# A change to a kernel

A Trainium2 kernel in raw Bass. Each change is traced through the code before it is run; then its result is given, and at the end why.

## The inputs

From the reference program:

~~~python
kernel_name = 'mk_flamingo_gated_d4_seqx_r8_3b4ec9'
~~~

The reference program's inputs, by name, type and shape:

~~~text
x: float32 [4, 512, 128]
ctx_1024: float32 [4, 77, 128]
mask_Bx1xSxS2_ff0: float32 [4, 1, 512, 77]
mask_1x1xSxS2_ik1: int32 [1, 1, 512, 77]
mask_Bx1x1xS2_fk0: float32 [4, 1, 1, 77]
g_xattn: float32 [4]
g_ffn: float32 [4]
L0_xattn_Wq: float32 [128, 128]
L0_xattn_bq: float32 [128]
L0_xattn_Wk: float32 [128, 128]
L0_xattn_bk: float32 [128]
L0_xattn_Wv: float32 [128, 128]
L0_xattn_bv: float32 [128]
L0_xattn_Wo: float32 [128, 128]
L0_xattn_bo: float32 [128]
L0_ffn_w_gate: float32 [352, 128]
L0_ffn_w_up: float32 [352, 128]
L0_ffn_w_down: float32 [128, 352]
L1_xattn_wo_w: float32 [128, 128]
L1_xattn_wo_b: float32 [128]
L1_ffn_router_w: float32 [8, 128]
L1_ffn_router_b: float32 [8]
L1_ffn_w1: float32 [8, 128, 512]
L1_ffn_b1: float32 [8, 512]
L1_ffn_w2: float32 [8, 512, 128]
L1_ffn_b2: float32 [8, 128]
L1_ffn_gamma: float32 [128]
L1_ffn_beta: float32 [128]
L2_xattn_Wq: float32 [8, 8]
L2_xattn_Wk: float32 [8, 8]
L2_xattn_Wv: float32 [8, 8]
L2_xattn_Wo: float32 [128, 128]
L2_xattn_bo: float32 [128]
L2_ffn_weight: float32 [128, 128]
L2_ffn_bias: float32 [128]
L3_xattn_WQ: float32 [128, 128]
L3_xattn_WK: float32 [128, 128]
L3_xattn_WV: float32 [128, 128]
L3_xattn_WO: float32 [128, 128]
L3_ffn_router_w: float32 [16, 128]
L3_ffn_bias: float32 [16]
L3_ffn_gate_w: float32 [16, 128, 128]
L3_ffn_up_w: float32 [16, 128, 128]
L3_ffn_down_w: float32 [16, 128, 128]
L3_ffn_sh_gate_w: float32 [128, 256]
L3_ffn_sh_up_w: float32 [128, 256]
L3_ffn_sh_down_w: float32 [256, 128]
~~~

## The kernel

This version passes the check below. Parts that the changes do not touch are left out, as marked.

~~~python
from contextlib import ExitStack
import numpy as np
import concourse.bass as bass
from concourse import mybir
F32 = mybir.dt.float32
F32R = mybir.dt.float32r
BF16 = mybir.dt.bfloat16
I32 = mybir.dt.int32
ALU = mybir.AluOpType
ACT = mybir.ActivationFunctionType
AX_X = mybir.AxisListType.X
B, S, D = 4, 512, 128
K = 77
H, DH = 16, 8
P = 128
TPB = S // P
T = B * TPB
L = 4
N = L * B
G = 4
HG = H // G
GK = HG * K
FI = 352
FQ = [(0, 128), (128, 128), (256, 96)]
F1 = 512
NE = 16
NG, EPG, TKG, TOPK = 4, 4, 2, 4
NX = NE + 2
CH = [(0, 110), (110, 88), (198, 110)]
RUNS = [(0, 0, 77, 0, 0), (1, 0, 33, 0, 77), (1, 33, 77, 1, 0), (2, 0, 44, 1, 44), (2, 44, 77, 2, 0), (3, 0, 77, 2, 33)]
NCH = 3 * G
VC = 18
NV = 4 * G
PAIRS = [(0, 0), (0, 1), (1, 1), (1, 2)]
ORDER = [(2 * f + i, j) for f in range(2) for i, j in ((0, 0), (0, 1), (1, 0), (1, 1), (0, 2), (1, 2))]
QUADS = [((0, 0, 0), (0, 1, 1), (1, 0, 0), (1, 1, 1)), ((0, 0, 1), (0, 1, 2), (1, 0, 1), (1, 1, 2))]
PTR = 8
def pos_of(g, j): return ORDER.index((g, j))
HEADS = (1, 2, 3)
def units_of(l, k, c):
    if l in HEADS and k == -1:
        return [(1, u) for u in range(3 * c - 24, min(3 * c - 21, 10))] if c >= 8 else []
    if k == -1 and c > 5:
        return [(1, u) for u in (range(2) if c == 6 else range(2 * c - 14, 2 * c - 12) if c > 7 else ())]
    first = 10 if k == 0 else 0
    return [(k + 1, u) for u in range(first + 3 * c, min(first + 3 * c + 3, 4 * TPB))] if 0 <= k + 1 < B else []
def quads_with(q): return 4 * (q // NCH) + 2 * (q % NCH // 6) + (1 if q % NCH % 6 in (0, 2) else 2)
KS = 98
SHARED = [NE, NE + 1]
STEPS = [(b, e) for b in (0, 1) for e in SHARED] + [(b, e) for b in (0, 1) for e in range(NE)] \
    + [(b, e) for b in (2, 3) for e in SHARED + list(range(NE))]
# ... lines 52 to 65 stand in the diff
def up_bank(n): return 2 + (n + 2) % 3
def sum_bank(b): return 5 + b % 2
EPS = 1e-5
EXP_BITS = 0x7F800000
RSQRT_GUESS = float(0x5F3759DF)
SCALE = [8.0 ** -0.5, 1.0, 128.0 ** -0.5, 8.0 ** -0.5]
R_BV, R_BO0, R_BO1, R_B2, R_GAM, R_BET, R_BO2, R_FB2 = range(8)
def program(nc, a, out):
    with ExitStack() as ctx:
        def sb(name, shape, dt=F32):
            return ctx.enter_context(nc.sbuf_tensor(name, shape, dt))
        def sem(name):
            return ctx.enter_context(nc.semaphore(name))
        ps = ctx.enter_context(nc.psum_tensor("ps", [P, 8, 512], F32))
        x = sb("x", [P, T, D])
        xn = sb("xn", [P, T, D])
        xnT = sb("xnT", [P, B, S])
        ident = sb("ident", [P, P])
        identb = sb("identb", [P, P], BF16)
        wp = sb("wp", [P, 11, P])
        cst = sb("cst", [P, 97])
        headsel, groupsel, pick = cst[:, 0:16], cst[:, 16:20], cst[:, 20:21]
        bq, bk, b1 = cst[:, 21:25], cst[:, 25:29], cst[:, 29:33]
        l2rep = cst[:, 33:57].rearrange("p (w e) -> p w e", w=3)
        gates, wr, rbias = cst[:, 57:65], cst[:, 65:81], cst[:, 81:97]
        l2w = sb("l2w", [P, 3, P])
        rows = sb("rows", [P, 8, D])
        tg = sb("tg", [P, 8])
        ctxT = sb("ctxT", [P, B * K])
        with ExitStack() as lent:
            kcH = lent.enter_context(nc.sbuf_tensor("kcH", [P, L, B * K], F32R))
            kcL = lent.enter_context(nc.sbuf_tensor("kcL", [P, L, B * K], F32R))
        dwH = sb("dwH", [P, NX, P], F32R)
        sb("gap0", [P, 160])
        with ExitStack() as lent:
            vs = lent.enter_context(nc.sbuf_tensor("vs", [K, N, D], F32))
            m2T = lent.enter_context(nc.sbuf_tensor("m2T", [P, S], BF16))
        with ExitStack() as lent:
            dwS = lent.enter_context(nc.sbuf_tensor("dwS", [P, NX, P], F32))
        dwL = sb("dwL", [P, NX, P], F32R)
        m3f = sb("m3f", [P, B, K])
        m3h = sb("m3h", [P, B, K], F32R)
        repb = sb("repb", [P, GK], BF16)
        yb = sb("yb", [P, TPB, D])
        st = sb("st", [P, T, 6])
        mv = sb("mv", [P, T, 2])
        var = sb("var", [P, T])
        nhv = sb("nhv", [P, T])
        nt = sb("nt", [P, T])
        rs = sb("rs", [P, T])
        rd = sb("rd", [P, T])
        nsh = sb("nsh", [P, T])
        kmH = sb("kmH", [P, 2, GK], F32R)
        kmL = sb("kmL", [P, 2, GK], F32R)
        hiT = sb("hiT", [P, 2, S], F32R)
        loT = sb("loT", [P, 2, S], F32R)
        mraw = sb("mraw", [P, 2, TPB, H])
        mhl = sb("mhl", [P, G, 2, HG, TPB])
        mT = sb("mT", [P, 2, P], F32R)
        o_sb = sb("o_sb", [P, 2, S])
        rden = sb("rden", [P, 2, 4 * TPB, 2])
        att = sb("att", [P, TPB, D])
        attT = sb("attT", [P, S])
        qw = sb("qw", [P, 2, S])
        qs = sb("qs", [P, 2, 44])
        qs2 = sb("qs2", [P, 2, 2, 32])
        hscale = sb("hscale", [P, 2, 44])
        am = sb("am", [P, 16])
        w8 = sb("w8", [P, P])
        w8b = sb("w8b", [P, P], BF16)
        w8T = sb("w8T", [P, P], BF16)
        x8b = sb("x8b", [P, TPB, D], BF16)
        x8T = sb("x8T", [P, 2, S], BF16)
        y8 = sb("y8", [P, TPB, D], BF16)
# ... lines 140 to 213 left out
        stats_ready, xn_ready, rstd_ready, xT_ps, xT_ready = [sem(n) for n in (
            "stats_ready", "xn_ready", "rstd_ready", "xT_ps", "xT_ready")]
# ... lines 216 to 242 left out
        LN_ORDER = [(n, b) for n in range(4) for b in range(B)] \
# ... lines 244 to 246 left out
        SHIFTED = [(n, b) for n in (1, 2) for b in range(B)] + LN_ORDER[4 * B:6 * B] + [(7, b) for b in range(B)]
        BY_POOL = [m for m in LN_ORDER if m not in OWN]
        def shift_count(m): return [k for k in SHIFTED if (k in OWN) == (m in OWN)].index(m) + 1
# ... lines 250 to 258 left out
            def link(ins):
                n[0] += 1
                ins.then_inc(chain, 1)
                eng.wait_ge(chain, n[0])
            return link
        T_LN = [0, 2, 3, 4, 6, 7]
        def nT(t, b): return 4 * T_LN.index(t) + b
# ... lines 266 to 272 left out
        def values_out(eng, l):
# ... lines 274 to 277 left out
            for h, k0, k1, j, r0 in RUNS:
                m, c = PAIRS.index((h // 2, j)), h % 2 * DH
# ... lines 280 to 296 left out
        def _(sp):
# ... lines 298 to 341 left out
                             x[:, b * TPB:(b + 1) * TPB, :]).then_inc(stored, 16)
            def next_mask(i):
                if i >= 1:
                    sp.wait_ge(m1_taken, i)
                if i == 0:
                    sp.dma_start(m1s[:, 0:GK], a["rep"]).then_inc(ld_m1, 16)
                elif i <= B:
                    sp.dma_start(m1s[0:K, :], a["m1T"][i - 1]).then_inc(ld_m1, 16)
                else:
                    sp.dma_start(m1s[0:K, :].bitcast(I32), a["m2T"]).then_inc(ld_m1, 16)
            sp.wait_ge(const_set, 3)
            next_mask(0)
            def key_constants(r, done):
                sp.dma_start(KG[96:P, r, :, :].rearrange("p g k -> p (g k)").bitcast(F32), kst).then_inc(done, 16)
            keys_out(0)
            sp.wait_ge(ld_neg, 16)
            key_constants(0, neg_first)
            keys_out(1)
            keys_in(0)
            queries_in(0)
            key_constants(1, neg_in)
            key_constants(2, neg_in)
            keys_in(1)
            queries_in(1)
            ffn0_weights()
            maxima_in(sp, 0, (0, 1))
            values_in(0)
            values_in(1)
            keys_out(2)
            keys_in(2)
            values_in(2)
            sp.dma_start(m3f[:, :, :], a["m3"].partition_broadcast(P)).then_inc(ld_const, 16)
            sp.dma_start(repb[:, :], a["repb"]).then_inc(ld_const, 16)
            sp.dma_start(w1s[:, :], a["w1"]).then_inc(ld_ffn1, 16)
            sp.dma_start(w2s[:, :, :], a["w2"].rearrange("(c p) d -> p c d", p=P)).then_inc(ld_ffn1, 16)
            sp.dma_start(w8[:, :], a["w8"]).then_inc(ld_ffn1, 16)
            for l in range(L):
                for k in range(-2, B):
                    if k + 2 < B and l * B + k + 2 >= 2:
                        queries_in(l * B + k + 2)
                    if l == 0 and k in (-1, 1, 3):
                        next_mask((k + 3) // 2)
                    if 0 <= k + 1 < B and l * B + k + 1 > 0:
                        maxima_in(sp, l * B + k + 1, range(G))
                    if l == 1 and k in (-1, 1):
                        next_mask(4 + (k + 1) // 2)
                    if l == 2 and k == -1:
                        sp.wait_ge(f1_ps, B)
                        sp.dma_start(mst[:, :, :], a["moe_gate"]).then_inc(ld_moe, 16)
                        sp.dma_start(low[:, :, :], a["low"].partition_broadcast(P)).then_inc(ld_moe, 16)
                    if l == 2 and k == 1:
                        sp.wait_ge(moe_lo, 1)
                        sp.dma_start(mst[:, :, :], a["moe_up"]).then_inc(ld_moe, 16)
                    if k >= 0 and l * B + k + 3 < N:
                        keys_out(l * B + k + 3)
                        keys_in(l * B + k + 3)
                    if k == 0 and l + 1 < L:
                        sp.dma_start(v_parts[l + 1], a["vn"].unsqueeze(1).to_broadcast([P, B, NV * VC])).then_inc(v_fill[l + 1], 16)
                    if k == 1 and l + 1 < L:
                        values_out(sp, l + 1)
                    if k >= 0 and l * B + k + 3 < N:
                        values_in(l * B + k + 3)
                    if l == 3 and k == 0:
                        sp.dma_start(dwS[:, :, :], a["moe_down"]).then_inc(ld_down, 16)
            def weights_in(b, e):
                k = b * NE + e
                if e == 0:
                    sp.wait_ge(cT_ready, b + 1)
                    sp.dma_start(c_parts[b].rearrange("e (t p) -> t e p", p=P), cT[:, b % 2, :]).then_inc(c_out[b], 16)
                    sp.wait_ge(c_out[b], 16)
                if k >= CRING:
                    sp.wait_ge(sc_done, k - CRING + 1)
                else:
                    sp.wait_ge(st_ps, NCH * N)
                sp.dma_start(cb[:, k % CRING, :], c_parts[b, e].partition_broadcast(P)).then_inc(cb_in[k % CRING], 16)
# ... lines 417 to 423 stand in the diff
        @block.gpsimd
        def _(pool):
            link = linker(pool, pool_chain)
            pool.memset(wst[:, 0:2, 2, :], 0.0).then_inc(const_set, 1)
            pool.memset(m1s[:, :], 0.0).then_inc(const_set, 1)
            pool.memset(PT[:, :, :], 0.0).then_inc(const_set, 1)
            pool.wait_ge(const_set, 3)
            pool.memset(QG[96:P, 2, :, :].bitcast(F32), 1.0).then_inc(const_set, 1)
            pool.wait_ge(const_set, 4)
            def key_rows(n):
                l, b = n // B, n % B
                pool.wait_ge(k_lo, l + 1)
                if n >= 2:
                    pool.wait_ge(k_out[n % 2], 32 * (n // 2))
                for dst, src in ((kmH, kcH), (kmL, kcL)):
                    last = pool.tensor_tensor(
                        dst[:, n % 2, :].rearrange("p (h k) -> p h k", k=K),
                        src[:, l, b * K:(b + 1) * K].bitcast(F32).unsqueeze(1).to_broadcast([P, HG, K]),
                        groupsel[:, :].unsqueeze(2).to_broadcast([P, HG, K]), ALU.mult)
                last.then_inc(km_ready, 1)
            def split_maxima(n):
                pool.wait_ge(max_done, 4 * TPB * (n + 1))
                if n >= 1:
                    pool.wait_ge(mT_ps, n)
                m = mraw[:, n % 2, :, :].rearrange("p i (g h) -> p g h i", h=HG)
                link(pool.tensor_copy(mhl[:, :, 0, :, :].bitcast(F32R), m))
                pool.tensor_tensor(mhl[:, :, 1, :, :].bitcast(F32R), m, mhl[:, :, 0, :, :], ALU.subtract).then_inc(m_split, 1)
            def mask_parts(i):
                pool.wait_ge(ld_m1, 16 * (i + 1))
                if i == 0:
                    pool.tensor_copy(rep[:, :], m1s[:, 0:GK]).then_inc(m1_taken, 1)
                elif i <= B:
                    hi, lo = m1_of(i - 1)
                    link(pool.tensor_copy(hi[:, (i - 1) % 2, :], m1s[:, :]))
                    pool.tensor_tensor(lo[:, (i - 1) % 2, :], m1s[:, :], hi[:, (i - 1) % 2, :].bitcast(F32), ALU.subtract).then_inc(m1_taken, 1)
                else:
                    pool.tensor_scalar(m2T[:, :], m1s[:, :].bitcast(I32), 0.0, -1e20, ALU.is_equal, ALU.mult).then_inc(m1_taken, 1)
            def last_masks():
                pool.wait_ge(ld_const, 48)
                link(pool.tensor_scalar(m3f[:, :, :], m3f[:, :, :], -1e9 / SCALE[3], None, ALU.mult))
                link(pool.tensor_copy(m3h[:, :, :], m3f[:, :, :]))
                link(pool.tensor_scalar(m3h[:, :, :], m3h[:, :, :].bitcast(F32), pick[:, 0:1], None, ALU.mult))
                pool.tensor_tensor(m3f[:, :, :], m3f[:, :, :], m3h[:, :, :].bitcast(F32), ALU.subtract).then_inc(m3_scaled, 1)
                pool.wait_ge(m3_scaled, 1)
            def mask_rows(n):
                pool.wait_ge(st_ps, NCH * (n - 2))
                pool.wait_ge(rstd_ready, ln_count[0])
                pool.wait_ge(m_split, n - 1)
                pool.tensor_copy(KG[96:98, n % 3, :, :].rearrange("p g (h k) -> p (g h) k", k=K),
                                 m3f[96:98, n % B, :].unsqueeze(1).to_broadcast([2, H, K])).then_inc(m3_rows, 1)
                pool.wait_ge(m3_rows, n - 3 * B + 1)
            def split_experts(hi, lo, n):
                pool.wait_ge(ld_moe, 16 * (2 + n))
                pool.tensor_copy(hi[:, :, :], mst[:, :, :]).then_inc(moe_split, 1)
                pool.wait_ge(moe_split, n + 1)
                pool.tensor_tensor(lo[:, :, :], mst[:, :, :], hi[:, :, :].bitcast(F32),
                                   ALU.subtract).then_inc(moe_lo, 1)
            def split_down(j):
                if j == 0:
                    pool.wait_ge(ld_down, 16)
                    pool.wait_ge(km_ready, N)
                s = slice(6 * j, 6 * j + 6)
                pool.tensor_copy(dwH[:, s, :], dwS[:, s, :]).then_inc(dw_hi, 1)
                pool.wait_ge(dw_hi, j + 1)
                pool.tensor_tensor(dwL[:, s, :], dwS[:, s, :], dwH[:, s, :].bitcast(F32), ALU.subtract).then_inc(dw_lo, 1)
            ln_count = [0]
            def refine(m, nb=1):
                b = m[1]
                s = slice(b * TPB, (b + nb) * TPB)
                v, t, y = nhv[:, s], nt[:, s], rs[:, s]
                ln_count[0] += nb
                pool.wait_ge(stats_ready, LN_ORDER.index(m) + nb)
                for step in range(3):
                    link(pool.tensor_tensor(t, v, y, ALU.mult))
                    link(pool.tensor_tensor(t, t, y, ALU.mult))
                    link(pool.tensor_scalar(t, t, 1.5, None, ALU.add))
                    ins = pool.tensor_tensor(y, y, t, ALU.mult)
# ... lines 501 to 506 stand in the diff
                pool.wait_ge(rstd_ready, BY_POOL.index(m) + 1)
                link(pool.tensor_tensor(nsh[:, s], mv[:, s, 0], rs[:, s], ALU.mult))
                pool.tensor_scalar(nsh[:, s], nsh[:, s], -1.0, None, ALU.mult).then_inc(nsh_ready, 1)
            def work_of(j):
                v, nb = job_of(j)
                w = [qw[:, i, 0:nb * 16].rearrange("p (b e) -> p b e", e=16) for i in range(2)]
                s = [qs2[:, j % 2, i, 0:nb].unsqueeze(2).to_broadcast([P, nb, 16]) for i in range(2)]
                return v, w, s
            def quantise_begun(j):
                v, w, s = work_of(j)
                pool.wait_ge(z_scales, j + 1)
                if j >= 1:
                    wait_job(pool, j - 1)
                pool.tensor_tensor(w[0], v, s[1], ALU.mult).then_inc(z_scaled, 1)
            def quantise_ended(j):
                v, w, s = work_of(j)
                pool.wait_ge(z_steps, j + 1)
                link(pool.tensor_tensor(w[0], w[0], w[1], ALU.add))
                link(pool.tensor_tensor(w[0], w[0], w[1], ALU.subtract))
                pool.tensor_tensor(v, w[0], s[0], ALU.mult).then_inc(wq_ready if j < 3 else xq_done, 1)
            def multiply(j):
                h = fh[:, j % 3, :, :].rearrange("p t (n e) -> p (t n) e", e=16)
                v = qh[:, j % 2, 0, :].rearrange("p (n e) -> p n e", e=16)
                pool.wait_ge(hq_scaled, j + 1)
                pool.tensor_tensor(h, v, hscale[:, j % 2, :].unsqueeze(2).to_broadcast([P, 44, 16]),
                                   ALU.mult).then_inc(hq_done, 1)
            pool.wait_ge(ld_const, 16)
            key_rows(0)
            for w in range(3):
                last = pool.tensor_tensor(
                    l2w[:, w, :].rearrange("p (h e) -> p h e", e=DH),
                    l2rep[:, w:w + 1, :].to_broadcast([P, H, DH]),
                    headsel[:, :].unsqueeze(2).to_broadcast([P, H, DH]), ALU.mult)
            last.then_inc(l2w_ready, 1)
            key_rows(1)
            refine((0, 2), 2)
            pool.wait_ge(ld_ident, 16)
            pool.tensor_copy(identb[:, :], ident[:, :]).then_inc(const_set, 1)
            key_rows(2)
            for l in range(L):
                for k in range(-2, B + 1):
                    n = l * B + k
                    if l == 0 and k == 1:
                        quantise_begun(2)
                        quantise_ended(2)
                    if 0 <= k < B and n + 2 < N and n + 2 >= 3 * B:
                        mask_rows(n + 2)
                    if 0 <= k < B and n + 3 < N:
                        key_rows(n + 3)
                    if 0 <= k + 1 < B:
                        split_maxima(n + 1)
                    if l == 0 and k == 0:
                        for j in range(2):
                            quantise_begun(j)
                            quantise_ended(j)
                    if l == 0 and k in (2, 3):
                        quantise_begun(k + 1)
                        quantise_ended(k + 1)
                    if l == 0 and k == B:
                        multiply(0)
                    if l == 2 and k == -1:
                        refine((5, B - 1))
                        shift((5, B - 1))
                    if l == 0 and k in (-1, 1, 3):
                        mask_parts((k + 1) // 2)
                    if l == 1 and k in (-1, 0, 2):
                        mask_parts((3, 4, 0, 5)[k + 1])
                    if l == 1 and k == 1:
                        last_masks()
                    if l == 2 and k == 0:
# ... lines 577 to 583 stand in the diff
                    if l == 3 and 1 <= k <= 3:
                        split_down(k - 1)
                if l == 0:
                    for j in range(1, T // 2):
                        multiply(j)
                if l == 1:
                    for m in LN_ORDER[4 * B:6 * B]:
                        if m not in OWN and m != (5, B - 1):
                            refine(m)
                            shift(m)
                if l == 3:
                    for n, (b, e) in enumerate(STEPS):
                        if e < NE:
                            k = b * NE + e
# ... lines 598 to 603 stand in the diff
            act.dma_start(cst[:, :], a["cst"]).then_inc(ld_const, 16)
            act.dma_start(ident[:, :], a["ident"]).then_inc(ld_ident, 16)
            def kv_out(l):
                act.wait_ge(kv_ps, 2 * l + 1)
                act.activation(kcH[:, l, :], ps[:, 4 + l % 2, 0:B * K], ACT.Identity,
                               bias=bk[:, l:l + 1]).then_inc(k_hi, 1)
                act.wait_ge(kv_ps, 2 * l + 2)
                dst = vs[:, l * B:(l + 1) * B, :]
                act.activation(dst, ps[0:K, 6 + l % 2, :].rearrange("p (b d) -> p b d", b=B), ACT.Identity).then_inc(v_evac, 1)
            act.wait_ge(ld_const, 16)
            act.activation(tg[:, :], gates, ACT.Tanh).then_inc(tg_ready, 1)
            kv_out(0)
            act.dma_start(rows[:, :, :], a["rows"].partition_broadcast(P)).then_inc(ld_rows, 16)
            act.dma_start(v_parts[0], a["vn"].unsqueeze(1).to_broadcast([P, B, NV * VC])).then_inc(v_fill[0], 16)
            kv_out(1)
            def xT_out(t, b):
                act.wait_ge(xT_ps, nT(t, b) + 1)
                act.activation(xnT[:, b, :], ps[:, 6, :], ACT.Identity).then_inc(xT_ready, 1)
            def normalise_out(m):
                act.wait_ge(shift_of(m), shift_count(m))
                for i in range(m[1] * TPB, (m[1] + 1) * TPB):
                    ins = act.activation(xn[:, i, :], x[:, i, :], ACT.Identity, bias=nsh[:, i:i + 1], scale=rs[:, i:i + 1])
                ins.then_inc(xn_ready, 1)
            def sums_out(n, h):
                act.wait_ge(pv_done, 4 * (4 * n + 2 * h + 2))
                if n >= 1:
                    act.wait_ge(oT_ps, 2 * (n - 1) + h + 1)
                act.activation(o_sb[0:114, h, :], ps[0:114, 6 + h, :], ACT.Copy).then_inc(o_out, 1)
            def attT_out(n):
                act.wait_ge(attT_ps, n + 1)
                act.activation(attT[:, :], ps[:, tail_bank(n, 1), :], ACT.Copy).then_inc(attT_ready, 1)
            def ffn_input_out(b, bank):
                act.wait_ge(xT_ps, nT(7, b) + 1)
                act.activation(xnT[:, b, :], ps[:, bank, :], ACT.Copy).then_inc(xT_ready, 1)
            def input_high(b):
                act.wait_ge(xT_ready, nT(7, b) + 1)
                if b < 2:
                    act.wait_ge(q_out[b], 16 * N)
                act.activation(in_of(b)[0], xnT[:, b, :], ACT.Copy).then_inc(hi3_ready, 1)
            def router_out(ts, bank):
                act.wait_ge(rt_ps, ts.stop // TPB)
                act.activation(sco[:, ts, :], ps[:, bank, 0:(ts.stop - ts.start) * NE].rearrange("p (t e) -> p t e", e=NE),
                               ACT.Exp, scale=-1.0).then_inc(rt_sig, ts.stop // TPB - ts.start // TPB)
            def attention(l):
                def xT_one(b):
                    act.wait_ge(xT_ps, nT(2 * l, b) + 1)
                    act.activation(xnT[:, b, :], ps[:, q_bank(l, b), :], ACT.Copy).then_inc(xT_ready, 1)
                def q_one(b):
                    n = l * B + b
                    act.wait_ge(q_ps, n + 1)
                    if n >= 2:
                        act.wait_ge(q_out[n % 2], 32 * (n // 2))
                    act.activation(hiT[:, n % 2, :], ps[:, q_bank(l, b), :], ACT.Identity, bias=bq[:, l:l + 1]).then_inc(q_hi, 1)
                def parts_out(b):
                    act.wait_ge(q_hi, b + 1)
                    act.dma_start(q_parts[b, 0], hiT[:, b, :].bitcast(F32)).then_inc(q_out[b], 16)
                    act.wait_ge(q_lo, b + 1)
                    act.dma_start(q_parts[b, 1], loT[:, b, :].bitcast(F32)).then_inc(q_out[b], 16)
                def maxima_out(b):
                    n = l * B + b
                    act.wait_ge(mT_ps, n + 1)
                    if n >= 2:
                        act.wait_ge(mg_in[(n - 2) % 3], 64 * uses(n - 2))
                    act.activation(mT[:, n % 2, :], ps[:, 2, 0:P], ACT.Copy).then_inc(mT_ready, 1)
                def weigh(b, c):
                    q = (l * B + b) * NCH + c
                    w = CH[ORDER[c][1]][1]
                    act.wait_ge(st_ps, q + 1)
                    if q >= PTR:
                        act.wait_ge(pv_done, 4 * quads_with(q - PTR))
                    act.activation(PT[0:w, q % PTR, :], ps[0:w, 4 + q % 2, :], ACT.Exp, scale=SCALE[l]).then_inc(exp_done, 1)
                if l == 3:
                    last = B - 1
                else:
# ... lines 678 to 692 left out
                for k in range(-1, last + 1):
                    for c in range(NCH):
# ... lines 695 to 721 left out
                        if l == 3 and k in (2, 3):
# ... lines 723 to 725 left out
                            if c == (11, 9)[k - 2]:
                                router_out(slice((k - 2) * TPB, (k - 1) * TPB), 2)
# ... lines 728 to 765 left out
            def ffn1(xT_one, q_one):
                def inner_out(b):
                    m = (4, b)
                    act.wait_ge(shift_of(m), shift_count(m))
                    for i in range(b * TPB, (b + 1) * TPB):
                        ins = act.activation(xn[:, i, :], xn[:, i, :], ACT.Identity, bias=nsh[:, i:i + 1], scale=rs[:, i:i + 1])
# ... lines 772 to 808 left out
            def ffn3():
# ... lines 810 to 819 left out
                def result_out(b):
                    act.wait_ge(f3_step, STEPS.index((b, NE - 1)) + 1)
# ... lines 822 to 825 left out
                for n in range(NS):
# ... lines 827 to 830 left out
                    if n in WEIGHTS_AT:
                        weights_out(WEIGHTS_AT[n])
                    if n >= 1:
                        hidden_high(n - 1)
                    if n == LATE_OUT:
                        attT_out(N - 1)
                    if n in INPUT_AT:
                        ffn_input_out(INPUT_AT[n], 7)
                        input_high(INPUT_AT[n])
                    if n == ROUTER_AT:
                        router_out(slice(2 * TPB, 4 * TPB), 7)
                    if n in RESULT_AT:
                        result_out(RESULT_AT[n])
# ... lines 844 to 849 left out
        def _(dve):
# ... lines 851 to 912 left out
            def statistics(src, b):
                tiles = range(b * TPB, (b + 1) * TPB)
                s = slice(b * TPB, (b + 1) * TPB)
# ... lines 916 to 921 left out
                dve.tensor_scalar(nhv[:, s], mv[:, s, 1], EPS, -0.5, ALU.add, ALU.mult)
                link(dve.tensor_scalar(var[:, s], mv[:, s, 1], EPS, None, ALU.add))
                dve.tensor_scalar(rs[:, s].bitcast(I32), var[:, s].bitcast(I32), -0.5, RSQRT_GUESS,
                                  ALU.mult, ALU.add).then_inc(stats_ready, 1)
            def refine_own(m):
                b = m[1]
                v, t, y = [w[:, b * TPB:(b + 1) * TPB] for w in (nhv, nt, rs)]
                dve.wait_ge(stats_ready, LN_ORDER.index(m) + 1)
                for step in range(3):
# ... lines 931 to 933 left out
                if m in SHIFTED:
                    s = slice(b * TPB, (b + 1) * TPB)
                    link(dve.tensor_tensor(nsh[:, s], mv[:, s, 0], rs[:, s], ALU.mult))
                    dve.tensor_scalar(nsh[:, s], nsh[:, s], -1.0, None, ALU.mult).then_inc(own_shift, 1)
            def apply(src, n, b):
                if (n, b) not in OWN:
                    dve.wait_ge(rstd_ready, BY_POOL.index((n, b)) + 1)
                for i in range(b * TPB, (b + 1) * TPB):
                    ins = dve.tensor_scalar(xn[:, i, :], src[:, i, :], mv[:, i, 0:1], rs[:, i:i + 1], ALU.subtract, ALU.mult)
# ... lines 943 to 984 left out
            def route(b, part):
                ts = slice(b * TPB, (b + 1) * TPB)
# ... lines 987 to 1043 left out
            def last_statistics(src, p):
                tiles = range((B - 1) * TPB, B * TPB)
                s = slice((B - 1) * TPB, B * TPB)
# ... lines 1047 to 1055 left out
                if p == 3:
                    dve.tensor_scalar(nhv[:, s], mv[:, s, 1], EPS, -0.5, ALU.add, ALU.mult)
                    link(dve.tensor_scalar(var[:, s], mv[:, s, 1], EPS, None, ALU.add))
                    dve.tensor_scalar(rs[:, s].bitcast(I32), var[:, s].bitcast(I32), -0.5, RSQRT_GUESS,
                                      ALU.mult, ALU.add).then_inc(stats_ready, 1)
            def last_root(m, p):
                s = slice((B - 1) * TPB, B * TPB)
                v, t, y = nhv[:, s], nt[:, s], rs[:, s]
                if p == 0:
                    dve.wait_ge(stats_ready, LN_ORDER.index(m) + 1)
# ... lines 1066 to 1069 left out
                if p == 3:
                    link(dve.tensor_tensor(nsh[:, s], mv[:, s, 0], rs[:, s], ALU.mult))
# ... lines 1072 to 1083 left out
            def last_of_ffn1(u):
                s = slice((B - 1) * TPB, B * TPB)
# ... lines 1086 to 1132 left out
            def attention(l):
# ... lines 1134 to 1165 left out
                def after(k, c):
# ... lines 1167 to 1172 left out
                    if k == 3 and l == 3:
                        if c == 0:
                            scores_out(slice(0, TPB))
# ... lines 1176 to 1266 left out
            def ffn1(q_rest, maximum):
                def inner_sum(b):
                    s = slice(b * TPB, (b + 1) * TPB)
# ... lines 1270 to 1277 left out
                def residual(b):
                    s = slice(b * TPB, (b + 1) * TPB)
# ... lines 1280 to 1332 left out
            def ffn3():
# ... lines 1334 to 1343 left out
                for n, (b, e) in enumerate(STEPS):
# ... lines 1345 to 1350 left out
                    if n == LATE_IN:
                        normalise(N - 1, 1)
                    if n == LATE_Y:
                        last_residual(B - 1)
                    if n == 1:
                        scores_out(slice(TPB, 2 * TPB))
# ... lines 1357 to 1360 left out
                    if n == LATE_X:
                        normalise_batch(7, 3)
                    if n - 1 in INPUT_AT:
                        input_low(INPUT_AT[n - 1])
                    if n == ROUTER_AT + 1:
                        scores_out(slice(2 * TPB, 4 * TPB))
                    if n in ROUTE_AT:
                        route(*ROUTE_AT[n])
                    if n in RESIDUAL_AT:
                        residual(RESIDUAL_AT[n])
# ... lines 1371 to 1386 left out
        def _(pe):
# ... lines 1388 to 1402 left out
            def xn_transposed(t, b):
                pe.wait_ge(y_done, B * (t // 2 + 1))
                pe.wait_ge(xn_ready, 4 * t + b + 1)
                if b >= 1:
                    pe.wait_ge(xT_ready, nT(t, b))
# ... lines 1408 to 1415 left out
            def router(b, bank):
                pe.wait_ge(xT_ready, nT(7, b) + 1)
# ... lines 1418 to 1451 left out
            def attention(l):
# ... lines 1453 to 1462 left out
                def queries(b):
                    pe.wait_ge(xT_ready, nT(2 * l, b) + 1)
                    pe.matmul(ps[:, q_bank(l, b), :], wq_of(l), xnT[:, b, :], start=True, stop=True).then_inc(q_ps, 1)
                def scores(b, i, g):
                    n = l * B + b
                    u = n * 4 * TPB + i * G + g
                    q = slice(i * P, (i + 1) * P)
# ... lines 1470 to 1510 left out
                def turned_scores(b, c):
# ... lines 1512 to 1518 left out
                    o, r = ps[0:w, 4 + q % 2, :], slice(r0, r0 + w)
# ... lines 1520 to 1527 left out
                def weighted_sums(b, f, s):
# ... lines 1529 to 1534 left out
                    for i, t, j in QUADS[s]:
                        g, p0 = 2 * f + i, 32 * (2 * i + t)
                        q = n * NCH + pos_of(g, j)
                        pe.matmul(ps[p0:p0 + VC, 6 + f, :], VN[:, n % 3, g * 4 + PAIRS.index((t, j)), :], PT[:, q % PTR, :],
# ... lines 1539 to 1621 left out
            def up(i):
                b, q = i // TPB, slice(i % TPB * P, (i % TPB + 1) * P)
# ... lines 1624 to 1674 left out
            def ffn1(turn_input, queries, scores):
# ... lines 1676 to 1686 left out
                for b in range(B):
                    pe.wait_ge(xT_ready, nT(3, b) + 1)
# ... lines 1689 to 1715 left out
                    if b >= 2:
                        pe.wait_ge(f2_read, b - 1)
                    for i in range(TPB):
                        ins = pe.matmul(ps[:, 6 + b % 2, i * D:(i + 1) * D], x8T[:, b % 2, i * P:(i + 1) * P], w8T[:, :], start=True, stop=True)
                    ins.then_inc(f2_ps, 1)
                    if b >= 2:
                        turn_input(b - 2)
                        queries(b - 2)
                for u in range(4 * TPB):
                    scores(0, u // G, u % G)
                    fill(2)
            def ffn3():
                def gate_up(n, b, e):
                    pe.wait_ge(xlo_done, b + 1)
                    hi, lo = in_of(b)
                    if n == 0:
                        pe.wait_ge(moe_lo, 2)
                        pe.wait_ge(max_done, 4 * TPB * N)
                        pe.wait_ge(exp_done, NCH * N - 1)
                    if n == 1:
                        pe.wait_ge(rt_sig, 2)
                    if n == 2:
                        pe.wait_ge(att_done, 2 * N - 1)
                    g, u = ps[:, n % 2, :], ps[:, up_bank(n), :]
                    if n >= 2:
                        pe.wait_ge(s3_done, n - 1)
                    pe.matmul(g, gH[:, e, :], hi, start=True, stop=False)
                    pe.matmul(g, gH[:, e, :], lo, start=False, stop=False)
                    pe.matmul(g, gL[:, e, :], hi, start=False, stop=True).then_inc(g3_ps, 1)
                    if n >= 3:
                        pe.wait_ge(h_lo, n - 2)
                    pe.matmul(u, uH[:, e, :], hi, start=True, stop=False)
                    pe.matmul(u, uH[:, e, :], lo, start=False, stop=False)
                    pe.matmul(u, uL[:, e, :], hi, start=False, stop=True).then_inc(u3_ps, 1)
                def down(n, b, e):
                    pe.wait_ge(h_hi, n + 1)
                    pe.wait_ge(h_lo, n + 1)
                    if n == 0:
                        pe.wait_ge(dw_lo, 3)
                        pe.wait_ge(exp_done, NCH * N)
                    if (b, e) == (1, NE):
                        pe.wait_ge(cT_ready, 1)
                    if b >= 2 and e == NE:
                        pe.wait_ge(y3_ready, b - 1)
                    o, r = ps[:, sum_bank(b), :], n % 3
                    pe.matmul(o, dwH[:, e, :], hH[:, r, :], start=e == NE, stop=False)
                    pe.matmul(o, dwL[:, e, :], hH[:, r, :], start=False, stop=False)
                    pe.matmul(o, dwH[:, e, :], hL[:, r, :], start=False, stop=e == NE - 1).then_inc(f3_step, 1)
                def turn_result(b):
                    pe.wait_ge(y3_ready, b + 1)
                    if b == 0:
                        pe.wait_ge(cT_ready, 2)
                    if b == 1:
                        pe.wait_ge(cT_ready, 3)
                    if b == 2:
                        pe.wait_ge(cT_ready, 4)
                    if b == 3:
                        pe.wait_ge(x_final, 3)
                    for i in range(TPB):
                        ins = pe.transpose(ps[:, 7, i * D:(i + 1) * D], y_sb[:, b % 2, i * P:(i + 1) * P], ident[:, :])
                    ins.then_inc(yT3_ps, 1)
                for n in range(NS + DLAG):
                    if n < NS:
                        gate_up(n, *STEPS[n])
                    if n == LATE_IN:
                        turn_sums(N - 1, 1)
                    if n == LATE_OUT:
                        att_transposed(N - 1)
                    if n == LATE_Y:
                        project(N - 1)
                    if n in INPUT_AT:
                        if INPUT_AT[n] == 2:
                            pe.wait_ge(y_done, N)
                        else:
# ... lines 1790 to 1795 stand in the diff
                        if WEIGHTS_AT[n] == 1:
                            pe.wait_ge(rt_sig, 4)
                        if WEIGHTS_AT[n] == 2:
                            pe.wait_ge(x_final, 1)
                        if WEIGHTS_AT[n] == 3:
                            pe.wait_ge(x_final, 2)
# ... lines 1802 to 1809 stand in the diff
            ffn3()
def kernel(**inputs):
    import concourse.bacc as bacc
    from concourse.bass_utils import run_bass_kernel_spmd as run
    return launch(inputs, bacc, run)
def layout(i):
    f = np.float32
    i = {k: np.asarray(v) for k, v in i.items()}
    col = lambda v: v.reshape(-1, P).T
    zero = np.zeros(D, f)
    r = np.arange(P)
    owner = np.arange(GK) // K
    turned = np.arange(GK) % K
    kinit = np.zeros((32, G, GK), f)
    kinit[2:10] = -(np.arange(8)[:, None] % HG == owner).astype(f)[:, None, :]
    vn = np.zeros((P, NV, VC), f)
    for h, k0, k1, j, r0 in RUNS:
        for g in range(G):
            vn[r0:r0 + k1 - k0, g * 4 + PAIRS.index((h // 2, j)), 2 * DH + h % 2] = 1
    a = dict(
        x=i["x"],
        ident=np.eye(P, dtype=f),
        ctxT=i["ctx_1024"].reshape(B * K, D).T,
        wp=np.stack([i["L0_xattn_Wq"], i["L0_xattn_Wk"], i["L0_xattn_Wv"], i["L0_xattn_Wo"],
                     i["L1_xattn_wo_w"].T, i["L2_xattn_Wo"].T,
                     i["L3_xattn_WQ"], i["L3_xattn_WK"], i["L3_xattn_WV"], i["L3_xattn_WO"],
                     i["L3_xattn_WO"]], 1),
        rows=np.stack([i["L0_xattn_bv"], i["L0_xattn_bo"], i["L1_xattn_wo_b"], i["L1_ffn_b2"][0],
                       i["L1_ffn_gamma"], i["L1_ffn_beta"], i["L2_xattn_bo"], i["L2_ffn_bias"]]),
        kinit=kinit,
        cst=np.concatenate([(r[:, None] // DH == np.arange(H)).astype(f), (r[:, None] % 32 // DH == np.arange(HG)).astype(f),
                            (r[:, None] == 97).astype(f),
                            np.stack([i["L0_xattn_bq"], zero, zero, zero], 1), np.stack([i["L0_xattn_bk"], zero, zero, zero], 1),
                            col(i["L1_ffn_b1"][0]),
                            np.stack([np.tile(i["L2_xattn_" + n].T, (H, 1)) for n in ("Wq", "Wk", "Wv")], 1).reshape(P, 3 * DH),
                            np.tile(np.concatenate([i["g_xattn"], i["g_ffn"]]), (P, 1)),
                            i["L3_ffn_router_w"].T, np.tile(i["L3_ffn_bias"], (P, 1))], 1),
        rep=(r[:, None] == turned).astype(f),
        vn=vn.reshape(P, NV * VC),
        wgu=np.stack([i["L0_ffn_w_gate"], i["L0_ffn_w_up"]]),
        wd=i["L0_ffn_w_down"],
        m1T=i["mask_Bx1xSxS2_ff0"].reshape(B, S, K).transpose(0, 2, 1),
        m2T=i["mask_1x1xSxS2_ik1"].reshape(S, K).T,
        m3=i["mask_Bx1x1xS2_fk0"].reshape(B, K),
        w1=i["L1_ffn_w1"][0], w2=i["L1_ffn_w2"][0],
        w8=i["L2_ffn_weight"],
        moe_gate=np.concatenate([i["L3_ffn_gate_w"].transpose(1, 0, 2), i["L3_ffn_sh_gate_w"].reshape(D, 2, P)], 1),
        moe_up=np.concatenate([i["L3_ffn_up_w"].transpose(1, 0, 2), i["L3_ffn_sh_up_w"].reshape(D, 2, P)], 1),
        moe_down=np.concatenate([i["L3_ffn_down_w"].transpose(1, 0, 2), i["L3_ffn_sh_down_w"].reshape(2, P, D).transpose(1, 0, 2)], 1),
    )
    a = {k: np.ascontiguousarray(v) for k, v in a.items()}
    return a
def launch(inputs, bacc, run):
    nc = bacc.Bacc("TRN2", target_bir_lowering=False, num_devices=1)
    arrays = layout(inputs)
    aps = {k: nc.dram_tensor("in_" + k, v.shape, mybir.dt.from_np(v.dtype), kind="ExternalInput").ap()
           for k, v in arrays.items()}
    e = np.arange(NE)
    arrays["low"] = (e[None, :] < e[:, None]).astype(mybir.dt.np(BF16))
    arrays["repb"] = arrays["rep"].astype(mybir.dt.np(BF16))
    aps["repb"] = nc.dram_tensor("in_repb", (P, GK), BF16, kind="ExternalInput").ap()
    aps["low"] = nc.dram_tensor("in_low", (NE, NE), BF16, kind="ExternalInput").ap()
    out = nc.dram_tensor("out", (B, S, D), F32, kind="ExternalOutput").ap()
    program(nc, aps, out)
    r = run(nc, [{"in_" + k: v for k, v in arrays.items()}], core_ids=[0])
    return r.results[0]["out"]
~~~

## The check

Each version is built for the chip and then run in the instruction-level simulator with its race detector on. The run must end, and the outputs must be finite and agree with the reference within bounds. A version can fail by a data race, a semaphore race, a deadlock, NaN or inf, wrong values, a read of memory that it has not written, or a refusal by the build. The simulator fills memory that was never written with NaN and refuses most reads of bytes that still belong to an earlier tile.

## Change 1, to the kernel above

~~~diff
--- before.py
+++ after.py
@@ -52,14 +52,16 @@
 NS = len(STEPS)
 ROUTE_PARTS = 11
 CRING = 4
-WEIGHTS_AT = {0: 0, 15: 1, 31: 2, 50: 3}
+WEIGHTS_AT = {0: 0, 15: 1, 32: 2, 50: 3}
 RESULT_AT = {24: 0, 40: 1, 58: 2}
-RESIDUAL_AT = {26: 0, 42: 1, 60: 2}
+TURN_AT = {25: 0, 41: 1, 59: 2}
+RESIDUAL_AT = {27: 0, 43: 1, 61: 2}
 ROUTE_AT = {1 + p: (1, p) for p in range(ROUTE_PARTS)} | {15 + p + p // 2: (2, p) for p in range(ROUTE_PARTS)} \
     | {31 + p + p // 2: (3, p) for p in range(ROUTE_PARTS)}
-LATE_IN, LATE_OUT, LATE_Y, LATE_X = 0, 2, 3, 6
-INPUT_AT = {7: 2, 9: 3}
-ROUTER_AT = 12
+LATE_IN, LATE_OUT, LATE_Y, LATE_X = 0, 2, 3, 8
+INPUT_AT = {7: 2, 11: 3}
+ROUTER_AT = 13
+ROOT_AT = {4: 0, 5: 1, 6: 2}
 DLAG = 3
 def q_bank(l, b): return 5 if l == 1 and b < 2 else 2
 def h1_bank(c): return 3 + c % 2 * 4
@@ -417,7 +419,7 @@
             for b in range(B):
                 for e in range(NE):
                     weights_in(b, e)
-                    if b >= 1 and e == 8:
+                    if b >= 1 and e == 13:
                         store(b - 1)
             store(B - 1)
             sp.wait_ge(stored, 16 * B)
@@ -501,6 +503,19 @@
                     if step < 2:
                         link(ins)
                 ins.then_inc(rstd_ready, nb)
+            def refine_third(m, step):
+                s = slice(m[1] * TPB, (m[1] + 1) * TPB)
+                v, t, y = nhv[:, s], nt[:, s], rs[:, s]
+                if step == 0:
+                    pool.wait_ge(stats_ready, LN_ORDER.index(m) + 1)
+                link(pool.tensor_tensor(t, v, y, ALU.mult))
+                link(pool.tensor_tensor(t, t, y, ALU.mult))
+                link(pool.tensor_scalar(t, t, 1.5, None, ALU.add))
+                ins = pool.tensor_tensor(y, y, t, ALU.mult)
+                if step < 2:
+                    link(ins)
+                else:
+                    ins.then_inc(rstd_ready, 1)
             def shift(m):
                 b = m[1]
                 s = slice(b * TPB, (b + 1) * TPB)
@@ -577,7 +592,7 @@
                         split_experts(gH, gL, 0)
                     if l == 2 and k == 1:
                         split_experts(uH, uL, 1)
-                    if k >= 1:
+                    if k >= 1 and (l < 3 or k < B):
                         refine((2 * l + (l > 1) + 1, k - 1))
                         if l == 0:
                             shift((1, k - 1))
@@ -598,6 +613,8 @@
                             pool.wait_ge(s3_done, n + 1)
                             pool.wait_ge(cb_in[k % CRING], 16 * (k // CRING + 1))
                             pool.tensor_tensor(sg[:, n % 3, :], sg[:, n % 3, :], cb[:, k % CRING, :], ALU.mult).then_inc(sc_done, 1)
+                        if n in ROOT_AT:
+                            refine_third((8, B - 1), ROOT_AT[n])
         @block.scalar
         def _(act):
             link = linker(act, act_chain)
@@ -1790,6 +1807,7 @@
                             pe.wait_ge(xT_ready, nT(7, 2) + 1)
                         ffn_input(INPUT_AT[n], 7)
                     if n == ROUTER_AT:
+                        pe.wait_ge(xT_ready, nT(7, 3) + 1)
                         router(2, 7)
                         router(3, 7)
                     if n in WEIGHTS_AT:
@@ -1802,8 +1820,8 @@
                         turn_weights(WEIGHTS_AT[n])
                     if n >= DLAG:
                         down(n - DLAG, *STEPS[n - DLAG])
-                    if n in RESULT_AT:
-                        turn_result(RESULT_AT[n])
+                    if n in TURN_AT:
+                        turn_result(TURN_AT[n])
                 turn_result(B - 1)
             for l in range(L):
                 attention(l)
~~~

### Trace

1. Hunks in order.
 - Tables: `WEIGHTS_AT` batch 2 moves from 31 to 32. PE gets its own `TURN_AT` 25/41/59, while ACT keeps `RESULT_AT` 24/40/58. `RESIDUAL_AT` becomes 27/43/61. `LATE_X` goes from 6 to 8, `INPUT_AT` batch 3 from 9 to 11, and `ROUTER_AT` from 12 to 13. `ROOT_AT` is new. PSUM bank 7 is concerned.
 - SP: `store(b - 1)` moves from e 8 to e 13.
 - Pool: new `refine_third` on `nhv`, `nt`, `rs`, with `stats_ready` and `rstd_ready`.
 - Pool: the main loop skips `refine` at l=3, k=4. `refine_third((8, B - 1), …)` runs in the STEPS loop after n = 4, 5, 6.
 - PE: new wait `xT_ready >= nT(7, 3) + 1` before the routers.
 - PE: `turn_result` is keyed by `TURN_AT`.

2. STEPS by hand. Indices 0..3 are the shared experts of batches 0 and 1. Then (0,0..15) is 4..19, (1,0..15) is 20..35, batch 2 is 36..53 and batch 3 is 54..71, so NS = 72. With DLAG 3 the last down of batch 0 is issued at PE step 22, of batch 1 at 38, and of batch 2 at 56. ACT `result_out` waits `f3_step` 20, 36, 54 at its steps 24, 40, 58. PE `turn_result` at 25, 41, 59 waits `y3_ready` 1, 2, 3. Each producer sits at an earlier step than its consumer.

3. Does the removed refine leave the right arithmetic? Old call at l=3, k=4: `2*3 + 1 + 1` = 8, batch 3, hence (8,3). The new call names (8, B-1), the same pair. Three thirds perform three rounds of t=v*y, t=t*y, t+1.5, y*t. Steps 0 and 1 end in `link(ins)`, so the next round reads a completed `rs`. Step 2 ends in `then_inc(rstd_ready, 1)`, as `refine` with nb=1 does. Inside a round the three `t` operations are linked, and the last one waits on the third. Values and count match.

4. `ln_count` is not raised by `refine_third`. Its printed reader is `mask_rows`, called for n + 2 < N inside the layer loop. Those calls come before `ffn3`, and the old increment came at k=B after the last of them. No waited value changes.

5. Could Pool now be blocked, or block DVE? Old order: Pool waited for `stats_ready` of (8,3) before any STEPS work, so DVE reached those statistics with no `sc_done` at all. New order: Pool does step 4 first, needing `s3_done` 5 and `cb_in[0]` 16, then waits for the same statistics. DVE's path to them cannot need more from Pool than before. Pool steps 5 and 6 need `s3_done` 6 and 7, and `cb` for k=1, 2. SP fills these after `cT_ready` 1 (ACT step 0), with the ring of four free. DVE asks for `rstd_ready` in the step-8 `normalise_batch`, after its own steps 4..6. Pool step 7 follows the third third, so even a DVE wait at step 8 on scaling of step 7 can be met. No cycle.

6. Is step 4 on Pool exposed by running before the statistics? It writes `sg[:, 1, :]` after `s3_done` 5 and reads `cb[:, 0, :]` after its DMA count 16. `refine_third` touches other buffers. `rs` of batch 3 is written by DVE before `stats_ready`, which step 0 waits on, and read by `apply` under `BY_POOL.index(...) + 1`. `normalise_batch` itself is left out, so its exact wait is not seen, but its semaphore counts are unchanged.

7. Input of batch 3. DVE normalises at 8, PE calls `ffn_input(3, 7)` at 11, ACT `ffn_input_out(3, 7)` and `input_high(3)` at 11, DVE `input_low(3)` at 12. At PE step 11 the else arm waits `xT_ready` nT(7,2)+1 = 23, which ACT gives at step 7, so bank 7's earlier reader has finished. `gate_up` first uses batch 3 at 54, behind `xlo_done` 4. Input of batch 2 at PE 7 waits `y_done` N, from DVE's late residual at 3. Batch 0's turned weights in bank 6 were read before `cT_ready` 1, which down of (1,16) awaited at PE step 5.

8. Router. `router(2, 7)` would by itself wait only for 23, while ACT may still read bank 7 for batch 3. The PSUM page of the Trainium skill calls a PE write beside another engine's access to a bank and quadrant a collision. The new wait is for nT(7,3)+1 = 24, the increment attached to that very ACT read, with PE's `ffn_input(3)` issued two steps earlier. It is closed, and reachable: ACT's step 11 copy needs PE step 11 only. ACT `router_out` is at 13 and DVE `scores_out` at 14. The route of batch 2 starts at DVE 15. `turn_weights(1)` at PE 15 waits `rt_sig` 4.

9. Bank 7 afterwards.
 - Weights 1 at 15, read by ACT: `turn_result(0)` at 25 waits `cT_ready` 2.
 - Residual 0 reads at DVE 27: `turn_weights(2)` at 32 waits `x_final` 1.
 - `turn_result(1)` at 41 waits `cT_ready` 3, from ACT step 32.
 - Residual 1 at 43: weights 3 at 50 waits `x_final` 2.
 - `turn_result(2)` at 59 waits `cT_ready` 4. Residual 2 is at 61, and the final turn waits `x_final` 3.
 
 Every reader precedes the next writer through a count that only that reader raises.

10. Do those waits form a cycle? At PE 32, `x_final` 1 needs DVE 27, which needs `yT3_ps` from PE 25. DVE steps up to 27 need `g3`/`u3` of steps no later than 27, already issued. The pairs 50 with 43 and the tail with 61 behave likewise.

11. Weights 2 at 32. Route (2,10) falls at 15+10+5 = 30; (3,0) at DVE 31, now one step ahead of the turn. Question: can route 3 overwrite batch 2's coefficients before PE reads them? The route body and `turn_weights` are left out. For batch 1 the turn at 15 and DVE's (2,0) at 15 were already not ordered by step number alone. If DVE instead waits for the turn, PE 32 needs `s3_done` 31 (steps 0..30) and `h_lo` 30, probably given before the route at 31. The printed lines show no fault; this remains unseen.

12. The late weights for SP: batch 2's `weights_in` e=0 waits `cT_ready` 3 from ACT 32, and its `cb` is first needed by Pool at 38. Nothing ACT needs up to 32 comes from k=32.

13. SP `store(0)` stands after k=29 (step 33), which needs `sc_done` 26, step 29. If it waits for residual 0 at DVE 27, Pool has cb through step 33, so DVE reaches 27. `store(1)` follows k=45 (step 51) against residual 43; `store(2)` follows k=61 (step 69) against 61. At the old e=8, `store(2)` would have stood after k=56, step 64, closer to 61. The move gives slack.

14. `y_sb[:, b % 2]` and `sum_bank(b)`: batch 2's first down at PE 39 waits `y3_ready` 1, batch 3's at 57 waits 2; ACT gave these at 24 and 40. `result_out(2)` at 58 reuses slot 0, turned at PE 25, well ahead; apart from the one on `f3_step`, its own waits are left out.

15. Operands: `refine_third` uses SBUF fp32 on Pool as `refine` does. No new PSUM access, no new buffer.

16. Weighing: the riskiest access is `router(2, 7)` writing bank 7 after ACT's batch 3 read, and `pe.wait_ge(xT_ready, nT(7, 3) + 1)` closes it. The split root keeps counts and order. The residual doubt is the hidden route/turn pair at 31/32. The forecast is a pass.

Verdict before the run: it passes the check (chance of passing: 85 in 100).

### Result

The version passed the check. It also gave the right result on a Trainium2 chip.

## Why change 1 passed

A near version failed with a data race:

~~~text
PsumBankConflict: PSUM bank conflict (core 0): PE WRITE(ps) and the earlier Activation READ(ps) both use PSUM bank 7, partitions 0-31, and nothing orders them: the earlier instruction is Activation instruction #507 and engine PE is only synchronized with Activation instructions through #506.
Prior Instruction I-2924 : ACT Activation wait:S[xT_ps]>=24 out=[dt.float32@xnT_set+1536:[[2048, 128], [1, 512]]] in=[dt.float32@ps_set+3584:[[4096, 128], [1, 512]], 0, 1, 0] func=ActivationFunctionType.Copy  update:S[xT_ready]++1
[cut]
~~~

From that version to this one:

~~~diff
--- before.py
+++ after.py
@@ -1808,4 +1808,5 @@
                         ffn_input(INPUT_AT[n], 7)
                     if n == ROUTER_AT:
+                        pe.wait_ge(xT_ready, nT(7, 3) + 1)
                         router(2, 7)
                         router(3, 7)
~~~

The place most easily broken is PSUM bank 7 between the batch 3 input and the router. ACT reads the bank in `ffn_input_out(INPUT_AT[n], 7)`, now at step 11, and PE overwrites it with `router(2, 7)` at step 13. That router's own wait is `nT(7, 2) + 1` = 23, met by the batch 2 copy. The batch 3 copy raises `xT_ready` to 24, and the added line waits for 24.

The near version lacks only that line. Its message names an ACT read of bank 7 that waits `xT_ps` 24 and raises `xT_ready`, so it is the batch 3 copy. PE is synchronized only through #506, and the copy is #507. #506 is likely `hidden_high(10)`: at step 13 `gate_up` waits `h_lo` 11, and ACT issues `hidden_high(n - 1)` at its step 11 just before the copy.

In the old kernel the copy stood at step 9 and the router at 12. There `h_lo` 10 likely implied `hidden_high(9)`, issued after the copy. The distance fell from three steps to two, so the indirect order was lost. The rule comes from the message and the PSUM page: two engines on one bank and quadrant need an order.

The trace in hindsight. The forecast was right. Step 8 decided it: it set 23 against 24 and named the added wait, and the near run reports that very pair. It did not say that the old distance of three steps had likely ordered the pair indirectly. Steps 6, 11 and 14 rested partly on left-out lines (`normalise_batch`, the route body with `turn_weights`, and `result_out`), and step 5 inferred where DVE forms the statistics. The pass settles the doubt in step 11 about the turn at 32 and the route at 31 for the checker, and the chip run gave the right result.

To carry over. When a software-pipelined schedule moves a PSUM reader and the next writer of its bank closer together, recount which reader instruction the writer's waits really cover, since an order that came indirectly from another step's semaphore can fall one instruction short.
